# A change to a kernel

A Trainium2 kernel in raw Bass. Each change is traced through the code before it is run; then its result is given, and at the end why.

## The inputs

The reference program's inputs, by name, type and shape:

~~~text
L0_attn_x: float32 [2, 4096, 256]
L0_attn_f_in_proj: float32 [1024, 256]
L0_attn_f_conv_w: float32 [512, 1, 4]
L0_attn_f_conv_b: float32 [512]
L0_attn_f_x_proj: float32 [96, 512]
L0_attn_f_dt_w: float32 [512, 64]
L0_attn_f_dt_b: float32 [512]
L0_attn_f_A_log: float32 [512, 16]
L0_attn_f_D: float32 [512]
L0_attn_f_out_proj: float32 [256, 512]
L0_attn_b_in_proj: float32 [1024, 256]
L0_attn_b_conv_w: float32 [512, 1, 4]
L0_attn_b_conv_b: float32 [512]
L0_attn_b_x_proj: float32 [96, 512]
L0_attn_b_dt_w: float32 [512, 64]
L0_attn_b_dt_b: float32 [512]
L0_attn_b_A_log: float32 [512, 16]
L0_attn_b_D: float32 [512]
L0_attn_b_out_proj: float32 [256, 512]
L0_attn_ln_g: float32 [256]
L0_attn_ln_b: float32 [256]
L0_ffn_w1_w: float32 [1024, 256]
L0_ffn_w1_s: float32 [1024]
L0_ffn_w2_w: float32 [1024, 256]
L0_ffn_w2_s: float32 [1024]
L0_ffn_h1_w: float32 [1024, 1024]
L0_ffn_h1_s: float32 [1024]
L0_ffn_h2_w: float32 [1024, 1024]
L0_ffn_h2_s: float32 [1024]
L0_ffn_w3_w: float32 [256, 1024]
L0_ffn_w3_s: float32 [256]
L0_c: float32 [2, 256]
L0_wmod: float32 [256, 1536]
~~~

## The kernel

This version passes the check below. Parts that the changes do not touch are left out, as marked.

~~~python
from contextlib import ExitStack
import concourse.bass as bass
from concourse import mybir
F32 = mybir.dt.float32
F32R = mybir.dt.float32r
I32 = mybir.dt.int32
ALU = mybir.AluOpType
ACT = mybir.ActivationFunctionType
P = 128
BATCH, SEQ, DM = 2, 4096, 256
DI, DS, DCONV, DTR, DH = 512, 16, 4, 64, 1024
LNK = 5
T = 512
NC = SEQ // T
NCH = BATCH * NC
TS = T // P
KM = DM // P
KI = DI // P
KH = DH // P
HALO = DCONV - 1
B0 = DTR
STEPS = DS * KI
# ... lines 23 to 42 stand in the diff
        self.batch = d % BATCH
        self.step = c + d // BATCH if isinstance(c, int) else c + (d // BATCH)
    def go(self, k):
        return Chunk(self.ps, self.c, self.d + k)
    def number(self):
        return BATCH * self.c + self.d if isinstance(self.c, int) else None
    def first(self):
        return self.number() == 0
    def last(self):
        return self.number() == NCH - 1
    def at(self, per_chunk, off):
        return self.c * (BATCH * per_chunk) + (per_chunk * (NCH * self.ps + self.d) + off)
# ... lines 55 to 57 left out
def wait(eng, sem, value):
    if not (isinstance(value, int) and value <= 0):
        eng.wait_ge(sem, value)
def adaln_mamba_ffn(nc, a, out, yb_dram, x1_dram, b_dram, w_raw):
# ... lines 62 to 65 left out
    with ExitStack() as ctx:
        def sem(name):
            return ctx.enter_context(nc.semaphore(name))
        def sbuf(c, name, shape, dt=F32):
            return c.enter_context(nc.sbuf_tensor(name, shape, dt))
        bank = [ctx.enter_context(nc.psum_tensor(f"bank{i}", [P, T], F32)) for i in range(8)]
        ident = sbuf(ctx, "ident", [P, P])
        cols = sbuf(ctx, "cols", [P, 2, NCOL])
        mod = sbuf(ctx, "mod", [P, 12, BATCH])
        gain = sbuf(ctx, "gain", [P, 4, BATCH, DM])
        norm_c = sbuf(ctx, "norm_c", [P, 2, TS])
        fcol = sbuf(ctx, "fcol", [P, 4, KH])
        s_raw = sem("w_raw")
        setup(nc, sbuf, a, bank, ident, cols, mod, gain, norm_c, fcol, w_raw, s_raw)
        S = {n: sem(n) for n in SEM_NAMES}
        for ps in range(2):
# ... lines 82 to 88 stand in the diff
def setup(nc, sbuf, a, bank, ident, cols, mod, gain, norm_c, fcol, w_raw, s_raw):
    with ExitStack() as c:
        ct = sbuf(c, "ct", [P, KM, BATCH])
        cs = sbuf(c, "cs", [P, KM, BATCH])
        cbc = sbuf(c, "cbc", [P, KM, BATCH, P])
        wmod = sbuf(c, "wmod", [P, KM, 6 * DM])
        lng = sbuf(c, "lng", [P, 3, DM])
        rows = sbuf(c, "rows", [P, BATCH, 6, DM])
        ones = sbuf(c, "ones", [P, P])
        sgn = sbuf(c, "sgn", [P, BATCH, DM])
        mag = sbuf(c, "mag", [P, BATCH, DM])
# ... lines 100 to 104 left out
        def _(sp):
            sp.dma_start(ct[:, :, :], a["cT"].rearrange("(k p) b -> p k b", p=P)).then_inc(s_in, 16)
            sp.dma_start(wmod[:, :, :], a["wmod"].rearrange("(k p) n -> p k n", p=P)).then_inc(s_in, 16)
            sp.dma_start(cols[:, 0, :], a["b_cols"]).then_inc(s_in, 16)
            sp.dma_start(cols[:, 1, :], a["f_cols"]).then_inc(s_in, 16)
            sp.dma_start(fcol[:, :, :], a["ffn_cols"]).then_inc(s_in, 16)
            for i, name in enumerate(("ln_g", "ln_b", "w3_s")):
                sp.dma_start(lng[:, i, :], a[name].partition_broadcast(P)).then_inc(s_in, 16)
        @block.gpsimd
        def _(pool):
            pool.memset(ident[:, :], 0.0).then_inc(s_pool, 1)
# ... lines 116 to 122 left out
        def _(act):
# ... lines 124 to 126 left out
            act.activation(cs[:, :, :], ct[:, :, :], ACT.Silu).then_inc(s_silu, 1)
            for d in range(2):
                act.activation(cols[:, d, COL_A:], cols[:, d, COL_A:], ACT.Exp).then_inc(s_a, 1)
        @block.tensor
        def _(pe):
            pe.wait_ge(s_silu, 1)
            for j in range(12):
                for k in range(KM):
                    last = pe.matmul(bank[0][:, 2 * j:2 * j + 2], wmod[:, k, j * P:(j + 1) * P], cs[:, k, :],
                                     start=(k == 0), stop=(k == KM - 1))
            last.then_inc(s_pe, 1)
            pe.wait_ge(s_v, 1)
            for b in range(BATCH):
                for j in range(3):
                    for k in range(KM):
                        last = pe.matmul(bank[1 + 3 * b + j][:, :], cbc[:, k, b, :],
                                         wmod[:, k, 2 * j * DM:2 * (j + 1) * DM], start=(k == 0), stop=(k == KM - 1))
            last.then_inc(s_pe, 1)
        @block.vector
        def _(dve):
# ... lines 147 to 153 left out
            for k in range(KM):
                for b in range(BATCH):
                    last = dve.tensor_scalar(cbc[:, k, b, :], ones[:, :], cs[:, k, b:b + 1], None, ALU.mult)
# ... lines 157 to 169 left out
            for part in (2, 5):
# ... lines 171 to 175 left out
                step(dve.tensor_tensor(g, sgn[:, :, :], mag[:, :, :], ALU.mult))
            for b in range(BATCH):
                ga, gb = rows[:, b, 2, :], rows[:, b, 5, :]
                step(dve.scalar_tensor_tensor(out=gain[:, 0, b, :], in0=ga, scalar=0.25, in1=lng[:, 0, :],
                                              op0=ALU.mult, op1=ALU.mult))
                step(dve.tensor_scalar(t0[:, b, :], rows[:, b, 1, :], 1.0, None, ALU.add))
                step(dve.tensor_tensor(gain[:, 1, b, :], ga, t0[:, b, :], ALU.mult))
                step(dve.tensor_tensor(t0[:, b, :], rows[:, b, 0, :], lng[:, 1, :], ALU.add))
                step(dve.tensor_tensor(gain[:, 2, b, :], ga, t0[:, b, :], ALU.mult))
                step(dve.tensor_tensor(gain[:, 3, b, :], gb, lng[:, 2, :], ALU.mult))
# ... lines 186 to 195 stand in the diff
            return c.enter_context(nc.sbuf_tensor(f"{w}{name}", shape, F32))
        w_in = sb("w_in", [P, KM, 2 * DI])
        w_x = sb("w_x", [P, KI, DTR + 2 * DS])
        w_dt = sb("w_dt", [DTR, DI])
        w_out = sb("w_out", [P, KI, DM])
        diag = sb("diag", [P, KI * DCONV, P])
        xin = sb("xin", [P, TS, DM])
        xn = sb("xn", [P, TS, DM])
        stat = sb("stat", [P, TS, 6])
        mv = sb("mv", [P, TS, 4])
        hT = sb("hT", [P, KM, T])
        xpre = sb("xpre", [P, KI, T + HALO])
        halo = sb("halo", [P, BATCH, KI, HALO])
        xi = sb("xi", [P, BATCH, KI, T])
# ... lines 210 to 212 left out
        dbB = sb("dbB", [P, T])
        Ct = sb("Ct", [P, BATCH, TS, DS])
        Bs = sb("Bs", [P, 2, BP, T])
        dBx = sb("dBx", [P, 2, KI, T])
        h = sb("h", [P, 2, KI, T])
        state = sb("state", [P, BATCH, DS, KI])
        acc = sb("acc", [P, BATCH, TS, DI])
        ysb = sb("ysb", [P, BATCH, TS, DM])
        if not reverse:
            ybt = sb("ybt", [P, TS, DM])
            xres = sb("xres", [P, TS, DM])
            dst = sb("dst", [P, TS, 6])
            dmv = sb("dmv", [P, TS, 4])
            mva = sb("mva", [P, BATCH, TS, 4])
            mvb = sb("mvb", [P, BATCH, TS, 4])
# ... lines 228 to 245 stand in the diff
        def wait_drained(eng, ch, i):
            b, k = job(ch, i)
            eng.wait_ge(drain[b], k + 1)
        def wait_free(eng, ch, i):
            b, k = job(ch, i)
            wait(eng, drain[b], k)
        def schedule(eng, body, flush, prologue):
            prologue(Chunk(ps, 0, 0))
            for d in range(BATCH):
                body(Chunk(ps, 0, d))
# ... lines 256 to 261 left out
        def has(ch, k):
            return ch.number() is None or 0 <= ch.number() + k < NCH
        @block.sync
        def _(sp):
            for dst, src in ((w_in[:, :, :], a[w + "in_projT"].rearrange("(k p) n -> p k n", p=P)),
# ... lines 267 to 269 left out
                sp.dma_start(dst, src).then_inc(S["w_in"], 16)
            def load_x(ch):
                wait(sp, S["ln"], ch.at(LNK, 0))
                sp.dma_start(xin[:, :, :], x_v[ch.batch, ch.time(reverse)]).then_inc(S["x_in"], 16)
            def store_b(ch):
                wait_drained(sp, ch, J_B)
                sp.dma_start(b_dram[ch.batch], dbB[B0:B0 + DS, :]).then_inc(S["b_st"], 16)
            def load_b(ch, j):
                wait(sp, S["dbx"], ch.at(DS, BP * (j - 1)))
                if j == 0:
                    sp.sem_inc(S["go"], 1)
                    sp.wait_ge(S["b_st"], ch.at(16, 16))
                sp.dma_start(Bs[:, j % 2, :, :], b_dram[ch.batch, BP * j:BP * (j + 1), :].partition_broadcast(P)
                             ).then_inc(b_in[j % 2], 16)
            def load_join(ch):
                f = Chunk(0, ch.c, ch.d)
                wait(sp, S["comb"], f.at(CBK, 0))
                sp.dma_start(ybt[:, :, :], yb_v[ch.batch, ch.time(False)]).then_inc(S["yb_in"], 16)
                sp.dma_start(xres[:, :, :], x_v[ch.batch, ch.time(False)]).then_inc(S["xr_in"], 16)
            def store_x1(ch):
# ... lines 290 to 296 stand in the diff
                load_x(ch.go(1))
                store_b(ch)
                load_b(ch, 0)
                load_b(ch, 1)
            def body(ch):
                if has(ch, 2):
# ... lines 303 to 316 left out
            def flush(ch):
# ... lines 318 to 321 left out
                    load_join(ch)
                    store_x1(ch)
                sp.wait_ge(S["y_out"], ch.at(16, 16))
            schedule(sp, body, flush, prologue)
        @block.tensor
        def _(pe):
# ... lines 328 to 353 stand in the diff
                        if k == 0:
                            if m == 0:
# ... lines 356 to 369 stand in the diff
                        if half == 0:
# ... lines 371 to 380 stand in the diff
                    if g == AT_Y[m]:
                        if m == 0:
                            pe.wait_ge(S["stt"], ch.at(STEPS, STEPS))
                        turn(J_Y[m], lambda s: acc[:, q, s, m * P:(m + 1) * P], m, ch)
                for i in range(2):
                    r = g - AT_OUT[i]
                    if 0 <= r < 4:
# ... lines 388 to 400 stand in the diff
                wait(pe, S["stt"], ch.at(STEPS, TS * s + t - 1))
                for m in range(KI):
                    mm = pe.transpose(HT[t % 2][:, m * P:(m + 1) * P], h[:, s % 2, m, t * P:(t + 1) * P], ident[:, :])
                mm.then_inc(S["ht_fill"], 1)
            def body(ch):
                for s in range(DS):
                    for t in range(TS):
                        if s:
                            turn_h(ch, s - 1, t)
                        elif has(ch, -1):
# ... lines 411 to 415 left out
            def prologue(ch):
                pe.wait_ge(S["w_in"], 64 * (ps + 1))
                pe.wait_ge(S["init"], SINIT * (ps + 1))
                for g in range(STEPS):
                    front(ch, g)
            def flush(ch):
                for t in range(TS):
                    turn_h(ch, DS - 1, t)
                for g in range(STEPS):
                    tail(ch, g)
            schedule(pe, body, flush, prologue)
        @block.scalar
        def _(act):
            def front(ch, g):
                q = ch.batch
# ... lines 431 to 439 stand in the diff
                        if m == 0:
                            wait(act, S["halo"], ch.at(2, -2))
                            act.wait_ge(S["init"], SINIT * (ps + 1))
# ... lines 443 to 516 stand in the diff
                    decay(ch, k)
                    front(ch, STEPS + k)
                    if has(ch, -1):
                        tail(ch.go(-1), k)
                    if has(ch, 1):
                        front(ch.go(1), k)
                    silu(ch, k)
# ... lines 524 to 532 stand in the diff
            schedule(act, body, flush, prologue)
        @block.gpsimd
        def _(pool):
            def norm(ch):
                pool.wait_ge(S["ln"], ch.at(LNK, 2))
                pool.tensor_tensor(mv[:, :, 2], mv[:, :, 1], norm_c[:, 0, :], ALU.add).then_inc(S["ln"], 1)
                pool.wait_ge(S["ln"], ch.at(LNK, 3))
# ... lines 540 to 552 stand in the diff
                pool.wait_ge(S["comb"], f.at(CBK, 4))
                pool.tensor_tensor(dmv[:, :, 3], dmv[:, :, 2], norm_c[:, 1, :], ALU.pow).then_inc(S["comb"], 1)
            def body(ch):
                q = ch.batch
                for s in range(DS):
# ... lines 558 to 562 left out
                    wait(pool, S["scan"], ch.at(STEPS, KI * (s - 1)))
                    pool.tensor_tensor(dBx[:, s % 2, :, :], u[:, q, :, :],
                                       Bs[:, (s // BP) % 2, s % BP, :].unsqueeze(1).broadcast_to((P, KI, T)),
                                       ALU.mult).then_inc(S["dbx"], 1)
                    if s == 4 and not reverse and has(ch, -2):
# ... lines 568 to 577 stand in the diff
                norm(ch.go(1))
            def flush(ch):
                if not reverse:
                    join(ch.go(-1))
                gate(ch)
# ... lines 583 to 586 left out
        def _(dve):
            def norm(ch, slot):
                if slot == 11:
                    dve.wait_ge(S["x_in"], ch.at(16, 16))
                    wait(dve, S["ln"], ch.at(LNK, 0))
                    for s in range(TS):
                        ins = dve.bn_stats(stat[:, s, :], xin[:, s, :])
                    ins.then_inc(S["ln"], 1)
                if slot == 12:
                    if not reverse:
                        wait(dve, S["kept"], Chunk(0, ch.c, ch.d).at(1, 0))
                        dve.sem_inc(S["go"], 1)
                    dve.wait_ge(S["ln"], ch.at(LNK, 1))
                    dve.sem_inc(S["go"], 1)
                    for s in range(TS):
                        ins = dve.bn_aggr(mv[:, s, 0:2], stat[:, s, :])
# ... lines 603 to 610 stand in the diff
                                                ALU.subtract, ALU.mult)
                    ins.then_inc(S["ln"], 1)
            def keep_moments(ch):
                f = Chunk(0, ch.c, ch.d)
                if has(ch, -1):
                    q = ch.go(-1).batch
                    dve.wait_ge(S["kept"], f.at(1, 0))
                    dve.tensor_copy(mvb[:, q, :, :], mva[:, q, :, :]).then_inc(S["moved"], 1)
                if has(ch, 1):
                    dve.wait_ge(S["ln"], ch.go(1).at(LNK, 4))
                    wait(dve, S["moved"], f.at(1, 0))
# ... lines 622 to 640 stand in the diff
                f = Chunk(0, ch.c, ch.d)
                def after(k):
                    dve.wait_ge(S["comb"], f.at(CBK, k))
# ... lines 644 to 651 stand in the diff
                    after(1)
                    for s in range(TS):
                        ins = dve.bn_stats(dst[:, s, :], y[:, s, :])
                    ins.then_inc(S["comb"], 1)
                if slot == 2:
                    after(2)
                    dve.sem_inc(S["go"], 1)
# ... lines 659 to 661 left out
                if slot == 3:
                    after(3)
                    dve.tensor_scalar(dmv[:, :, 2], dmv[:, :, 1], 1 / 16, EPS, ALU.mult, ALU.add).then_inc(S["comb"], 1)
# ... lines 665 to 670 left out
                if slot == 6:
                    after(6)
                    dve.tensor_tensor(y, y, gains(0), ALU.mult).then_inc(S["comb"], 1)
# ... lines 674 to 680 left out
                if slot == 7:
                    after(8)
                    dve.tensor_tensor(ybt[:, :, :], ybt[:, :, :], gains(1), ALU.mult).then_inc(S["comb"], 1)
                if slot == 8:
                    after(9)
                    dve.tensor_tensor(y, y, ybt[:, :, :], ALU.add).then_inc(S["comb"], 1)
                if slot == 9:
                    after(10)
                    dve.tensor_tensor(y, y, xres[:, :, :], ALU.add).then_inc(S["comb"], 1)
                if slot == 10:
                    after(11)
                    dve.tensor_tensor(y, y, gains(2), ALU.add).then_inc(S["comb"], 1)
            def scan(ch, s, m):
                q = ch.batch
                k = KI * s + m
                if m == 0:
                    wait(dve, S["ht_fill"], ch.at(STEPS, TS * (s - 1)))
# ... lines 698 to 704 stand in the diff
                dve.tensor_copy(state[:, ch.batch, s, :], h[:, s % 2, :, END]).then_inc(S["save"], 1)
            def weigh(ch, s, t):
                q = ch.batch
                dve.wait_ge(S["ht_fill"], ch.at(STEPS, TS * s + t + 1))
                scale = Ct[:, q, t, s:s + 1]
                if s == 0:
                    if t == 0:
                        wait_drained(dve, ch, J_C)
                    dve.tensor_scalar(acc[:, q, t, :], HT[t % 2][:, :], scale, None, ALU.mult).then_inc(S["stt"], 1)
                else:
                    dve.wait_ge(S["stt"], ch.at(STEPS, TS * (s - 1) + t + 1))
                    dve.scalar_tensor_tensor(out=acc[:, q, t, :], in0=HT[t % 2][:, :], scalar=scale,
                                             in1=acc[:, q, t, :], op0=ALU.mult, op1=ALU.add).then_inc(S["stt"], 1)
# ... lines 718 to 736 left out
            def prologue(ch):
                dve.wait_ge(S["w_in"], 64 * (ps + 1))
                for k in range(KI * DCONV):
                    ins = dve.tensor_scalar(diag[:, k, :], ident[:, :], cv[:, COL_CW + k:COL_CW + k + 1], None, ALU.mult)
                ins.then_inc(S["init"], 1)
                dve.memset(halo[:, :, :, :], 0.0).then_inc(S["init"], 1)
                dve.memset(state[:, :, :, :], 0.0).then_inc(S["init"], 1)
                dve.wait_ge(S["init"], SINIT * (ps + 1))
# ... lines 745 to 752 left out
            def flush(ch):
# ... lines 754 to 758 left out
                if not reverse:
# ... lines 760 to 763 left out
                    dve.tensor_copy(mvb[:, ch.batch, :, :], mva[:, ch.batch, :, :]).then_inc(S["moved"], 1)
# ... lines 765 to 768 left out
def ffn(nc, sem, sbuf, bank, ident, mod, gain, norm_c, fcol, w_raw, s_raw, x1_v, out_v):
# ... lines 770 to 773 left out
    NBK = 6
# ... lines 775 to 777 left out
    with ExitStack() as c:
# ... lines 779 to 784 left out
        xn = sbuf(c, "xn2", [P, TS, DM])
# ... lines 786 to 788 left out
        hT = sbuf(c, "hT2", [P, 2, KM, T], F32R)
# ... lines 790 to 803 left out
        S = {n: c.enter_context(nc.semaphore("f_" + n)) for n in
             ("x_in0", "x_in1", "ln", "go", "fin", "o_out", "hi", "lo", "ones", "w_hi", "w_odd", "odd_pe",
              *(f"w_in{i}" for i in range(len(weights))),
              *(f"fill{i}" for i in range(NBK)), *(f"drain{i}" for i in range(NBK)))}
        fill = [S[f"fill{i}"] for i in range(NBK)]
        drain = [S[f"drain{i}"] for i in range(NBK)]
# ... lines 810 to 822 left out
        def wait_filled(eng, ch, i):
            b, k = job(ch, i)
            eng.wait_ge(fill[b], k + 1)
        def wait_drained(eng, ch, i):
            b, k = job(ch, i)
            eng.wait_ge(drain[b], k + 1)
        def wait_free(eng, ch, i):
            b, k = job(ch, i)
            wait(eng, drain[b], k)
# ... lines 832 to 842 left out
        def _(sp):
            def load(ch):
                if ch.number() is None or ch.number() >= BATCH:
                    sp.wait_ge(S["fin"], ch.go(-BATCH).at(2, 2))
                sp.dma_start(x1[:, ch.batch, :, :], x1_v[ch.batch, ch.time(False)]).then_inc(S[f"x_in{ch.batch}"], 16)
            def body(ch):
                if not ch.last():
                    load(ch.go(1))
                sp.wait_ge(S["fin"], ch.at(2, 2))
                sp.sem_inc(S["go"], 1)
                sp.dma_start(out_v[ch.batch, ch.time(False)], ot[:, :, :]).then_inc(S["o_out"], 16)
            load(Chunk(0, 0, 0))
            sp.wait_ge(s_raw, 16 * len(weights))
            for i, (dst, name) in enumerate(weights):
                sp.dma_start(dst[:, :, :].bitcast(F32), w_raw[name].rearrange("(k p) n -> p k n", p=P)
                             ).then_inc(S[f"w_in{i}"], 16)
            schedule(sp, body)
            sp.wait_ge(S["o_out"], 16 * NCH)
        @block.tensor
        def _(pe):
            def program(one_pass):
# ... lines 864 to 867 left out
                def layer(ch, i, wt, m, src, kn, first_tile):
                    wait_free(pe, ch, i)
                    for k in range(kn):
                        if first_tile is not None:
                            pe.wait_ge(S["lo"], tile(ch, first_tile + k) + 1)
                        for half in range(2):
                            mm = product(bank[job(ch, i)[0]][:, :], wt[:, k, m * P:(m + 1) * P], src[:, half, k, :],
                                         k == 0 and half == 0, k == kn - 1 and half == 1)
                    mm.then_inc(fill[job(ch, i)[0]], 1)
                def turn(ch):
                    pe.wait_ge(S["ln"], ch.at(FLN, 5))
                    for k in range(KM):
                        b = job(ch, F_LN + k)[0]
                        wait_free(pe, ch, F_LN + k)
                        for s in range(TS):
                            mm = pe.transpose(bank[b][:, s * P:(s + 1) * P], xn[:, s, k * P:(k + 1) * P], ident[:, :])
                        mm.then_inc(fill[b], 1)
                def body(ch):
# ... lines 886 to 894 left out
                    for i in range(2):
                        b = job(ch, F_3 + i)[0]
                        wait_free(pe, ch, F_3 + i)
                        for s in range(2):
                            tok = slice((2 * i + s) * P, (2 * i + s + 1) * P)
                            for k in range(KH):
                                if i == 0 and s == 0:
                                    pe.wait_ge(S["lo"], tile(ch, X_H2 + k) + 1)
                                for half in range(2):
                                    mm = product(bank[b][:, s * DM:(s + 1) * DM], ga[:, half, k, tok], w3[:, k, :],
                                                 k == 0 and half == 0, k == KH - 1 and half == 1)
                        mm.then_inc(fill[b], 1)
# ... lines 907 to 910 left out
            pe.matmul(bank[7][0:1, 0:len(pieces)], ones[:, :], odd[:, :], start=True, stop=True).then_inc(S["odd_pe"], 1)
# ... lines 912 to 918 left out
        def _(act):
            def evacuate(ch, i, j, dst, func, **args):
                b = job(ch, i)[0]
                wait_filled(act, ch, i)
                act.activation(dst, bank[b][:, :], func, **args).then_inc(S["hi"], 1)
                wait(act, S["lo"], tile(ch, j) + 1 - XR)
                act.activation(raw[:, j % XR, :], bank[b][:, :], func, **args).then_inc(drain[b], 1)
            def norm_out(ch):
                q = ch.batch
                for k in range(KM):
                    evacuate(ch, F_LN + k, X_LN + k, hT[:, 0, k, :], ACT.Identity, bias=mod[:, 6 + k, q:q + 1],
                             scale=mod[:, 8 + k, q:q + 1])
# ... lines 931 to 959 left out
        def _(pool):
            def norm(ch):
                pool.wait_ge(S["ln"], ch.at(FLN, 2))
                pool.tensor_tensor(mv[:, :, 3], mv[:, :, 1], norm_c[:, 0, :], ALU.add).then_inc(S["ln"], 1)
                pool.wait_ge(S["ln"], ch.at(FLN, 3))
                pool.tensor_tensor(mv[:, :, 2], mv[:, :, 3], norm_c[:, 1, :], ALU.pow).then_inc(S["ln"], 1)
# ... lines 966 to 968 left out
        def _(dve):
            def norm(ch):
                q = ch.batch
                dve.wait_ge(S[f"x_in{q}"], ch.step * 16 + 16)
                wait(dve, S["ln"], ch.at(FLN, -1))
                for s in range(TS):
                    ins = dve.bn_stats(stat[:, s, :], x1[:, q, s, :])
                ins.then_inc(S["ln"], 1)
                dve.wait_ge(S["ln"], ch.at(FLN, 1))
                dve.sem_inc(S["go"], 1)
                for s in range(TS):
                    ins = dve.bn_aggr(mv[:, s, 0:2], stat[:, s, :])
                ins.then_inc(S["ln"], 1)
                dve.wait_ge(S["ln"], ch.at(FLN, 4))
                if not ch.first():
                    for k in range(KM):
                        wait_filled(dve, ch.go(-1), F_LN + k)
                for s in range(TS):
                    ins = dve.tensor_scalar(xn[:, s, :], x1[:, q, s, :], mv[:, s, 0:1], mv[:, s, 2:3],
                                            ALU.subtract, ALU.mult)
                ins.then_inc(S["ln"], 1)
# ... lines 990 to 992 left out
                dve.tensor_tensor(dst[:, 1], raw[:, j % XR, :], dst[:, 0].bitcast(F32), ALU.subtract).then_inc(S["lo"], 1)
# ... lines 994 to 1004 left out
                        wait(dve, S["lo"], tile(ch, X_12 + m) + 1 - XR)
# ... lines 1006 to 1076 left out
~~~

## The check

Each version is built for the chip and then run in the instruction-level simulator with its race detector on. The run must end, and the outputs must be finite and agree with the reference within bounds. A version can fail by a data race, a semaphore race, a deadlock, NaN or inf, wrong values, a read of memory that it has not written, or a refusal by the build. The simulator fills memory that was never written with NaN and refuses most reads of bytes that still belong to an earlier tile.

## Change 1, to the kernel above

~~~diff
--- before.py
+++ after.py
@@ -23,20 +23,26 @@
 EPS = 1e-5
 COL_CW, COL_CB, COL_DTB, COL_D, COL_A = 0, 16, 20, 24, 28
 NCOL = COL_A + KI * DS
-J_LN, J_X, J_Y, J_CONV, J_OUT, J_B, J_C, J_DT, J_Z = 0, (2, 3, 6, 7), (4, 5, 8, 9), 10, 14, 16, 17, 18, 22
-JOBS = 26
-TAIL = [*J_Y, J_OUT, J_OUT + 1]
-FRONT = [i for i in range(JOBS) if i not in TAIL]
-PASS_JOBS = NCH * JOBS
-AT_LN, AT_X, AT_Y, AT_CONV, AT_OUT = (0, 1), (3, 5, 10, 12), (7, 9, 14, 16), (17, 21, 25, 29), (33, 37)
-AT_B, AT_C, AT_DT, AT_Z = 41, 45, (48, 49, 51, 52), (54, 56, 58, 60)
+J_LN, J_X, J_Y, J_CONV = (0, 1), (2, 3, 5, 6), (4, 7, 8, 10), (9, 11, 12, 13)
+AT_LN, AT_X, AT_Y, AT_CONV = (0, 1), (5, 7, 10, 12), (9, 14, 15, 18), (17, 21, 25, 29)
+J_OUT, J_B, J_C, J_DT, J_Z = (14, 21), 15, 16, (17, 18, 19, 20), (22, 23, 24, 25)
+AT_OUT, AT_B, AT_C, AT_DT, AT_Z = (33, 49), 37, 41, (44, 45, 46, 48), (53, 55, 57, 59)
+NFB = 3
+BANK = (0, 1, 2, 0, 1, 2, 0, 1, 2, 0, 1, 1, 2, 0, 1, 2, 0, 1, 2, 0, 1, 2, 0, 1, 2, 0)
+TAIL = [*J_Y, *J_OUT]
+FRONT = [i for i in range(len(BANK)) if i not in TAIL]
+NDA = 3
+SLOT = [k % NDA for k in range(STEPS - 1)] + [1]
 ACT_LAG, DVE_LAG = 6, 2
-AT_SILU = (AT_CONV[1] + DCONV + ACT_LAG, AT_CONV[3] + DCONV + ACT_LAG)
-AT_EXP = AT_DT[3] + ACT_LAG + 1
-AT_LNP, AT_ADD = AT_EXP + 1, AT_EXP
+AT_SILU = tuple(p + DCONV - 1 + ACT_LAG + 2 for p in AT_CONV)
+AT_EXP = (AT_DT[1] + ACT_LAG + 1, AT_DT[3] + ACT_LAG + 1)
+AT_LNP = tuple(p + 1 for p in AT_EXP)
+AT_ADD = (AT_EXP[0] + 2, AT_EXP[1] + 1)
 BP = 4
 CBK = 12
 SINIT = 3
+def since_slot(k):
+    return next(n for n in range(1, STEPS) if SLOT[(k - n) % STEPS] == SLOT[k])
 class Chunk:
     def __init__(self, ps, c, d):
         self.ps, self.c, self.d = ps, c, d
@@ -82,7 +88,7 @@
             mamba_pass(nc, ps, a, bank, ident, cols, mod, gain, norm_c, x_v, yb_v, x1_v, b_dram, S)
         ffn(nc, sem, sbuf, bank, ident, mod, gain, norm_c, fcol, w_raw, s_raw, x1_v, out_v)
 SEM_NAMES = [
-    "w_in", "init", "go", "x_in", "ln", "fill0", "fill1", "drain0", "drain1", "halo", "xi", "z", "sp_exp", "sp_ln",
+    "w_in", "init", "go", "x_in", "ln", "fill0", "fill1", "fill2", "drain0", "drain1", "drain2", "halo", "xi", "z", "sp_exp", "sp_ln",
     "dt_done", "u_ready", "b_st", "b_in0", "b_in1", "da", "dbx", "scan", "save", "ht_fill", "stt", "gate", "y_out",
     "yb_in", "xr_in", "comb", "kept", "moved",
 ]
@@ -186,10 +192,10 @@
 def mamba_pass(nc, ps, a, bank, ident, cols, mod, gain, norm_c, x_v, yb_v, x1_v, b_dram, S):
     reverse = ps == 0
     w = "b_" if reverse else "f_"
-    FB, DA, HT = bank[0:2], bank[2:6], bank[6:8]
+    FB, DA, HT = bank[0:NFB], bank[NFB:NFB + NDA], bank[NFB + NDA:]
     flip = slice(None, None, -1) if reverse else slice(None)
     END = 0 if reverse else T - 1
-    fill, drain = (S["fill0"], S["fill1"]), (S["drain0"], S["drain1"])
+    fill, drain = [S[f"fill{i}"] for i in range(NFB)], [S[f"drain{i}"] for i in range(NFB)]
     b_in = (S["b_in0"], S["b_in1"])
     with ExitStack() as c:
         def sb(name, shape):
@@ -228,18 +234,18 @@
         block = c.enter_context(nc.Block())
         cv = cols[:, ps, :]
         def job(ch, i):
+            b = BANK[i]
+            front_jobs, tail_jobs = ([k for k in jobs if BANK[k] == b] for jobs in (FRONT, TAIL))
+            nf, nt = len(front_jobs), len(tail_jobs)
+            fronts_before, tails_before = (sum(k < i for k in jobs) for jobs in (front_jobs, tail_jobs))
             if i in TAIL:
-                if ch.last():
-                    base, off = 0, PASS_JOBS - len(TAIL) + TAIL.index(i)
-                elif ch.number() == NCH - 2:
-                    base, off = 0, PASS_JOBS - 2 * len(TAIL) + TAIL.index(i)
-                else:
-                    base, off = ch.c, JOBS * ch.d + 2 * len(FRONT) + i
-            elif ch.first() or ch.number() == 1:
-                base, off = 0, len(FRONT) * ch.number() + FRONT.index(i)
-            else:
-                base, off = ch.c, JOBS * ch.d + 2 * (len(FRONT) - JOBS) + i
-            return i % 2, base * JOBS + ((off - i % 2) // 2 + PASS_JOBS // 2 * ps)
+                if ch.number() is not None and ch.number() >= NCH - 2:
+                    n = ch.number() * nt + tails_before + NCH * nf
+                    return b, n + ps * NCH * (nf + nt)
+                return b, ch.at(nf + nt, tails_before + 2 * nf + fronts_before)
+            if ch.number() is not None and ch.number() < 2:
+                return b, ch.number() * nf + fronts_before + ps * NCH * (nf + nt)
+            return b, ch.at(nf + nt, fronts_before - 2 * nt + tails_before)
         def wait_filled(eng, ch, i):
             b, k = job(ch, i)
             eng.wait_ge(fill[b], k + 1)
@@ -290,7 +296,7 @@
                 sp.wait_ge(S["comb"], Chunk(0, ch.c, ch.d).at(CBK, CBK))
                 sp.dma_start(x1_v[ch.batch, ch.time(False)], ysb[:, ch.batch, :, :]).then_inc(S["y_out"], 16)
             def store_y(ch):
-                wait_drained(sp, ch, J_OUT + 1)
+                wait_drained(sp, ch, J_OUT[1])
                 sp.dma_start(yb_v[ch.batch, ch.time(True)], ysb[:, ch.batch, :, :]).then_inc(S["y_out"], 16)
             def prologue(ch):
                 load_x(ch)
@@ -328,26 +334,26 @@
             def turn(i, src, m, ch):
                 wait_free(pe, ch, i)
                 for s in range(TS):
-                    mm = pe.transpose(FB[i % 2][:, s * P:(s + 1) * P], src(s), ident[:, :])
-                mm.then_inc(fill[i % 2], 1)
+                    mm = pe.transpose(FB[BANK[i]][:, s * P:(s + 1) * P], src(s), ident[:, :])
+                mm.then_inc(fill[BANK[i]], 1)
             def part(ch, i, k, kn, lhsT, rhs, rows=P):
                 if k == 0:
                     wait_free(pe, ch, i)
-                mm = pe.matmul(FB[i % 2][0:rows, :], lhsT, rhs, start=(k == 0), stop=(k == kn - 1))
+                mm = pe.matmul(FB[BANK[i]][0:rows, :], lhsT, rhs, start=(k == 0), stop=(k == kn - 1))
                 if k == kn - 1:
-                    mm.then_inc(fill[i % 2], 1)
+                    mm.then_inc(fill[BANK[i]], 1)
             def front(ch, g):
                 q = ch.batch
                 for k in range(KM):
                     if g == AT_LN[k]:
                         if k == 0:
                             pe.wait_ge(S["ln"], ch.at(LNK, LNK))
-                        turn(J_LN + k, lambda s: xn[:, s, k * P:(k + 1) * P], k, ch)
+                        turn(J_LN[k], lambda s: xn[:, s, k * P:(k + 1) * P], k, ch)
                 for m in range(KI):
                     k = g - AT_X[m]
                     if 0 <= k < KM:
                         if m == 0:
-                            wait_drained(pe, ch, J_LN + k)
+                            wait_drained(pe, ch, J_LN[k])
                         part(ch, J_X[m], k, KM, w_in[:, k, m * P:(m + 1) * P], hT[:, k, :])
                     k = g - AT_CONV[m]
                     if 0 <= k < DCONV:
@@ -356,14 +362,14 @@
                                 pe.wait_ge(S["halo"], ch.at(2, 1))
                             wait_drained(pe, ch, J_X[m])
                         o = HALO - k if reverse else k
-                        part(ch, J_CONV + m, k, DCONV, diag[:, m * DCONV + k, :], xpre[:, m, o:o + T])
+                        part(ch, J_CONV[m], k, DCONV, diag[:, m * DCONV + k, :], xpre[:, m, o:o + T])
                     if g == AT_DT[m]:
-                        part(ch, J_DT + m, 0, 1, w_dt[:, m * P:(m + 1) * P], dbB[0:DTR, :])
+                        part(ch, J_DT[m], 0, 1, w_dt[:, m * P:(m + 1) * P], dbB[0:DTR, :])
                     k = g - AT_Z[m]
                     if 0 <= k < KM:
-                        part(ch, J_Z + m, k, KM, w_in[:, k, (KI + m) * P:(KI + m + 1) * P], hT[:, k, :])
+                        part(ch, J_Z[m], k, KM, w_in[:, k, (KI + m) * P:(KI + m + 1) * P], hT[:, k, :])
                     if g == AT_B + m:
-                        pe.wait_ge(S["xi"], ch.at(2, m // 2 + 1))
+                        pe.wait_ge(S["xi"], ch.at(KI, m + 1))
                         part(ch, J_B, m, KI, w_x[:, m, 0:B0 + DS], xi[:, q, m, :], B0 + DS)
                 for half in range(2):
                     if g == AT_C + half:
@@ -371,10 +377,10 @@
                             wait_free(pe, ch, J_C)
                         for s in (2 * half, 2 * half + 1):
                             for k in range(KI):
-                                mm = pe.matmul(FB[J_C % 2][:, s * DS:(s + 1) * DS], xi[:, q, k, s * P:(s + 1) * P],
+                                mm = pe.matmul(FB[BANK[J_C]][:, s * DS:(s + 1) * DS], xi[:, q, k, s * P:(s + 1) * P],
                                                w_x[:, k, B0 + DS:], start=(k == 0), stop=(k == KI - 1))
                         if half == 1:
-                            mm.then_inc(fill[J_C % 2], 1)
+                            mm.then_inc(fill[BANK[J_C]], 1)
             def tail(ch, g):
                 q = ch.batch
                 for m in range(KI):
@@ -388,13 +394,13 @@
                         if r == 0:
                             if i == 0:
                                 pe.wait_ge(S["gate"], ch.at(1, 1))
-                            wait_free(pe, ch, J_OUT + i)
+                            wait_free(pe, ch, J_OUT[i])
                         s = 2 * i + r // 2
                         for k in (0, 1) if r % 2 == 0 else (2, 3):
-                            mm = pe.matmul(FB[i][:, (r // 2) * DM:(r // 2 + 1) * DM], z[:, q, k, s * P:(s + 1) * P],
+                            mm = pe.matmul(FB[BANK[J_OUT[i]]][:, (r // 2) * DM:(r // 2 + 1) * DM], z[:, q, k, s * P:(s + 1) * P],
                                            w_out[:, k, :], start=(k == 0), stop=(k == KI - 1))
                         if r == 3:
-                            mm.then_inc(fill[i], 1)
+                            mm.then_inc(fill[BANK[J_OUT[i]]], 1)
             def turn_h(ch, s, t):
                 if t == 0:
                     pe.wait_ge(S["scan"], ch.at(STEPS, KI * (s + 1)))
@@ -431,9 +437,9 @@
                 g -= ACT_LAG
                 for k in range(KM):
                     if g == AT_LN[k]:
-                        wait_filled(act, ch, J_LN + k)
-                        act.activation(hT[:, k, :], FB[k][:, :], ACT.Identity, bias=mod[:, k, q:q + 1],
-                                       scale=mod[:, 2 + k, q:q + 1]).then_inc(drain[k], 1)
+                        wait_filled(act, ch, J_LN[k])
+                        act.activation(hT[:, k, :], FB[BANK[J_LN[k]]][:, :], ACT.Identity, bias=mod[:, k, q:q + 1],
+                                       scale=mod[:, 2 + k, q:q + 1]).then_inc(drain[BANK[J_LN[k]]], 1)
                 lo = 0 if reverse else HALO
                 for m in range(KI):
                     if g == AT_X[m] + KM - 1:
@@ -443,74 +449,77 @@
                             act.copy(xpre[:, :, T:] if reverse else xpre[:, :, 0:HALO],
                                      halo[:, q, :, :]).then_inc(S["halo"], 1)
                         wait_filled(act, ch, J_X[m])
-                        act.copy(xpre[:, m, lo:lo + T], FB[J_X[m] % 2][:, :]).then_inc(drain[J_X[m] % 2], 1)
+                        act.copy(xpre[:, m, lo:lo + T], FB[BANK[J_X[m]]][:, :]).then_inc(drain[BANK[J_X[m]]], 1)
                         if m == KI - 1:
-                            wait_drained(act, ch, J_X[KI - 2])
-                            wait_drained(act, ch, J_X[KI - 1])
+                            for i in range(KI):
+                                wait_drained(act, ch, J_X[i])
                             act.wait_ge(S["halo"], ch.at(2, 1))
                             act.copy(halo[:, q, :, :], xpre[:, :, 0:HALO] if reverse else xpre[:, :, T:]
                                      ).then_inc(S["halo"], 1)
                     if g == AT_CONV[m] + DCONV - 1:
-                        if m == 0:
-                            wait(act, S["gate"], ch.at(1, -1))
-                        wait_filled(act, ch, J_CONV + m)
-                        act.activation(xi[:, q, m, :], FB[m % 2][:, :], ACT.Identity,
-                                       bias=cv[:, COL_CB + m:COL_CB + m + 1]).then_inc(drain[m % 2], 1)
+                        wait_filled(act, ch, J_CONV[m])
+                        b = BANK[J_CONV[m]]
+                        act.activation(u[:, q, m, :], FB[b][:, :], ACT.Identity,
+                                       bias=cv[:, COL_CB + m:COL_CB + m + 1]).then_inc(drain[b], 1)
                     if g == AT_Z[m] + KM - 1:
-                        wait_filled(act, ch, J_Z + m)
-                        act.copy(z[:, q, m, :], FB[m % 2][:, :]).then_inc(drain[m % 2], 1)
+                        wait_filled(act, ch, J_Z[m])
+                        b = BANK[J_Z[m]]
+                        act.copy(z[:, q, m, :], FB[b][:, :]).then_inc(drain[b], 1)
                 if g == AT_B + KI - 1:
                     wait(act, S["b_st"], ch.at(16, 0))
                     wait_filled(act, ch, J_B)
-                    act.copy(dbB[0:B0 + DS, :], FB[J_B % 2][0:B0 + DS, :]).then_inc(drain[J_B % 2], 1)
+                    act.copy(dbB[0:B0 + DS, :], FB[BANK[J_B]][0:B0 + DS, :]).then_inc(drain[BANK[J_B]], 1)
                 if g == AT_C + 1:
                     wait(act, S["stt"], ch.at(STEPS, -STEPS))
                     wait_filled(act, ch, J_C)
-                    act.copy(Ct[:, q, :, :], FB[J_C % 2][:, 0:TS * DS].rearrange("p (t s) -> p t s", s=DS)
-                             ).then_inc(drain[J_C % 2], 1)
+                    act.copy(Ct[:, q, :, :], FB[BANK[J_C]][:, 0:TS * DS].rearrange("p (t s) -> p t s", s=DS)
+                             ).then_inc(drain[BANK[J_C]], 1)
                 for m in range(KI):
                     if g == AT_DT[m]:
-                        wait_filled(act, ch, J_DT + m)
+                        wait_filled(act, ch, J_DT[m])
                         bias = cv[:, COL_DTB + m:COL_DTB + m + 1]
-                        act.activation(u[:, q, m, :], FB[m % 2][:, :], ACT.Abs, bias=bias)
-                        act.activation(dt[:, q, m, :], FB[m % 2][:, :], ACT.Relu, bias=bias).then_inc(drain[m % 2], 1)
-                if g + ACT_LAG == AT_EXP:
-                    wait_drained(act, ch, J_DT + KI - 2)
-                    wait_drained(act, ch, J_DT + KI - 1)
-                    act.activation(u[:, q, :, :], u[:, q, :, :], ACT.Exp, scale=-1.0).then_inc(S["sp_exp"], 1)
-                if g + ACT_LAG == AT_LNP:
-                    act.wait_ge(S["sp_exp"], ch.at(1, 1))
-                    act.activation(u[:, q, :, :], u[:, q, :, :], ACT.Ln, bias=1.0).then_inc(S["sp_ln"], 1)
-            def silu(ch, g):
+                        b = BANK[J_DT[m]]
+                        act.activation(u[:, q, m, :], FB[b][:, :], ACT.Abs, bias=bias)
+                        act.activation(dt[:, q, m, :], FB[b][:, :], ACT.Relu, bias=bias).then_inc(drain[b], 1)
                 for half in range(2):
                     m = 2 * half
-                    if g == AT_SILU[half]:
+                    o = u[:, q, m:m + 2, :]
+                    if g + ACT_LAG == AT_EXP[half]:
+                        for i in (m, m + 1):
+                            wait_drained(act, ch, J_DT[i])
+                        act.activation(o, o, ACT.Exp, scale=-1.0).then_inc(S["sp_exp"], 1)
+                    if g + ACT_LAG == AT_LNP[half]:
+                        act.wait_ge(S["sp_exp"], ch.at(2, half + 1))
+                        act.activation(o, o, ACT.Ln, bias=1.0).then_inc(S["sp_ln"], 1)
+            def silu(ch, g):
+                for m in range(KI):
+                    if g == AT_SILU[m]:
                         if has(ch, 1):
                             xi_silu(ch.go(1), m)
-                        for i in (m, m + 1):
-                            wait_drained(act, ch, J_Z + i)
-                        o = z[:, ch.batch, m:m + 2, :]
+                        wait_drained(act, ch, J_Z[m])
+                        o = z[:, ch.batch, m, :]
                         act.activation(o, o, ACT.Silu).then_inc(S["z"], 1)
             def xi_silu(ch, m):
-                for i in (m, m + 1):
-                    wait_drained(act, ch, J_CONV + i)
-                o = xi[:, ch.batch, m:m + 2, :]
-                act.activation(o, o, ACT.Silu).then_inc(S["xi"], 1)
+                if m == 0:
+                    wait(act, S["gate"], ch.at(1, -1))
+                wait_drained(act, ch, J_CONV[m])
+                act.activation(xi[:, ch.batch, m, :], u[:, ch.batch, m, :], ACT.Silu).then_inc(S["xi"], 1)
             def tail(ch, g):
                 for i in range(2):
                     if g == AT_OUT[i] + 3 + ACT_LAG:
                         if i == 0:
                             wait(act, S["y_out"], ch.at(16, -16))
-                        wait_filled(act, ch, J_OUT + i)
-                        act.activation(ysb[:, ch.batch, 2 * i:2 * i + 2, :], FB[i][:, :].rearrange("p (s n) -> p s n", s=2),
-                                       ACT.Tanh, scale=0.5).then_inc(drain[i], 1)
+                        wait_filled(act, ch, J_OUT[i])
+                        b = BANK[J_OUT[i]]
+                        act.activation(ysb[:, ch.batch, 2 * i:2 * i + 2, :], FB[b][:, :].rearrange("p (s n) -> p s n", s=2),
+                                       ACT.Tanh, scale=0.5).then_inc(drain[b], 1)
             def decay(ch, k):
                 s, m = divmod(k, KI)
                 if k == 0:
-                    act.wait_ge(S["dt_done"], ch.at(1, 1))
-                wait(act, S["scan"], ch.at(STEPS, k - 3))
+                    act.wait_ge(S["dt_done"], ch.at(2, 2))
+                wait(act, S["scan"], ch.at(STEPS, k - since_slot(k) + 1))
                 col = COL_A + m * DS + s
-                act.activation(DA[k % 4][:, :], dt[:, ch.batch, m, :], ACT.Exp, scale=cv[:, col:col + 1]
+                act.activation(DA[SLOT[k]][:, :], dt[:, ch.batch, m, :], ACT.Exp, scale=cv[:, col:col + 1]
                                ).then_inc(S["da"], 1)
             def body(ch):
                 for k in range(STEPS):
@@ -524,9 +533,9 @@
             def prologue(ch):
                 for g in range(STEPS):
                     front(ch, g)
-                    for half in range(2):
-                        if g == AT_SILU[half]:
-                            xi_silu(ch, 2 * half)
+                    for m in range(KI):
+                        if g == AT_SILU[m]:
+                            xi_silu(ch, m)
             def flush(ch):
                 for g in range(STEPS):
                     tail(ch, g)
@@ -540,13 +549,13 @@
                 pool.tensor_tensor(mv[:, :, 3], mv[:, :, 2], norm_c[:, 1, :], ALU.pow).then_inc(S["ln"], 1)
             def make_u(ch):
                 q = ch.batch
-                pool.wait_ge(S["dt_done"], ch.at(1, 1))
+                pool.wait_ge(S["dt_done"], ch.at(2, 2))
                 pool.tensor_tensor(u[:, q, :, :], dt[:, q, :, :], xi[:, q, :, :], ALU.mult).then_inc(S["u_ready"], 1)
             def gate(ch):
                 q = ch.batch
-                pool.wait_ge(S["z"], ch.at(2, 2))
-                wait_drained(pool, ch, J_Y[2])
-                wait_drained(pool, ch, J_Y[3])
+                pool.wait_ge(S["z"], ch.at(KI, KI))
+                for m in range(KI):
+                    wait_drained(pool, ch, J_Y[m])
                 pool.tensor_tensor(z[:, q, :, :], z[:, q, :, :], xi[:, q, :, :], ALU.mult).then_inc(S["gate"], 1)
             def join(ch):
                 f = Chunk(0, ch.c, ch.d)
@@ -568,10 +577,10 @@
                         join(ch.go(-2))
                     if s == 5 and has(ch, -1):
                         gate(ch.go(-1))
+                    if s == DS - 1 and has(ch, 2):
+                        norm(ch.go(2))
                     if s == DS - 1 and has(ch, 1):
                         make_u(ch.go(1))
-                    if s == DS - 1 and has(ch, 2):
-                        norm(ch.go(2))
             def prologue(ch):
                 norm(ch)
                 make_u(ch)
@@ -603,8 +612,8 @@
                     ins.then_inc(S["ln"], 1)
                 if slot == 15:
                     if not ch.first():
-                        wait_filled(dve, ch.go(-1), J_LN)
-                        wait_filled(dve, ch.go(-1), J_LN + 1)
+                        wait_filled(dve, ch.go(-1), J_LN[0])
+                        wait_filled(dve, ch.go(-1), J_LN[1])
                     dve.wait_ge(S["ln"], ch.at(LNK, 4))
                     for s in range(TS):
                         ins = dve.tensor_scalar(xn[:, s, :], xin[:, s, :], mv[:, s, 0:1], mv[:, s, 3:4],
@@ -622,19 +631,22 @@
                     dve.tensor_copy(mva[:, ch.go(1).batch, :, :], mv[:, :, :]).then_inc(S["kept"], 1)
             def front(ch, g):
                 q = ch.batch
-                if g == AT_ADD:
-                    wait_drained(dve, ch, J_DT + KI - 2)
-                    wait_drained(dve, ch, J_DT + KI - 1)
-                    dve.wait_ge(S["sp_ln"], ch.at(1, 1))
-                    dve.tensor_tensor(dt[:, q, :, :], dt[:, q, :, :], u[:, q, :, :], ALU.add).then_inc(S["dt_done"], 1)
+                for half in range(2):
+                    m = 2 * half
+                    if g == AT_ADD[half]:
+                        for i in (m, m + 1):
+                            wait_drained(dve, ch, J_DT[i])
+                        dve.wait_ge(S["sp_ln"], ch.at(2, half + 1))
+                        dve.tensor_tensor(dt[:, q, m:m + 2, :], dt[:, q, m:m + 2, :], u[:, q, m:m + 2, :], ALU.add
+                                          ).then_inc(S["dt_done"], 1)
             def tail(ch, g):
                 q = ch.batch
                 for m in range(KI):
                     if g == AT_Y[m] + DVE_LAG:
                         wait_filled(dve, ch, J_Y[m])
                         dve.scalar_tensor_tensor(out=xi[:, q, m, :], in0=xi[:, q, m, :],
-                                                 scalar=cv[:, COL_D + m:COL_D + m + 1], in1=FB[J_Y[m] % 2][:, :],
-                                                 op0=ALU.mult, op1=ALU.add).then_inc(drain[J_Y[m] % 2], 1)
+                                                 scalar=cv[:, COL_D + m:COL_D + m + 1], in1=FB[BANK[J_Y[m]]][:, :],
+                                                 op0=ALU.mult, op1=ALU.add).then_inc(drain[BANK[J_Y[m]]], 1)
             def join(ch, slot):
                 q = ch.batch
                 y = ysb[:, q, :, :]
@@ -644,8 +656,8 @@
                 def gains(i):
                     return gain[:, i, q, :].unsqueeze(1).broadcast_to((P, TS, DM))
                 if slot == 0:
-                    wait_drained(dve, ch, J_OUT)
-                    wait_drained(dve, ch, J_OUT + 1)
+                    wait_drained(dve, ch, J_OUT[0])
+                    wait_drained(dve, ch, J_OUT[1])
                     dve.wait_ge(S["yb_in"], f.at(16, 16))
                     dve.tensor_tensor(y, y, ybt[:, :, :], ALU.add).then_inc(S["comb"], 1)
                 if slot == 1:
@@ -698,7 +710,7 @@
                     wait(dve, S["save"], ch.at(DS, s - 1))
                     dve.wait_ge(S["dbx"], ch.at(DS, s + 1))
                 dve.wait_ge(S["da"], ch.at(STEPS, k + 1))
-                dve.tensor_tensor_scan(h[:, s % 2, m, flip], DA[k % 4][:, flip], dBx[:, s % 2, m, flip],
+                dve.tensor_tensor_scan(h[:, s % 2, m, flip], DA[SLOT[k]][:, flip], dBx[:, s % 2, m, flip],
                                        state[:, q, s, m:m + 1], ALU.mult, ALU.add).then_inc(S["scan"], 1)
             def keep_state(ch, s):
                 dve.wait_ge(S["scan"], ch.at(STEPS, KI * (s + 1)))
~~~

### Trace

**Step 1. The diff, hunk by hunk.**
- Constants: job numbers become tuples; `BANK` maps 26 jobs to 3 front banks; `SLOT` is a 3-slot decay ring with step 63 in slot 1; new `AT_*` positions; `since_slot`.
- `SEM_NAMES`: adds `fill2` and `drain2`.
- `mamba_pass` head: FB = banks 0-2, DA = 3-5, HT = 6-7.
- `job`: per-bank counts of fills and drains.
- `store_y`: waits for `J_OUT[1]`.
- PE `turn`, `part`, `front`, `tail`: banks from `BANK`; B waits for `xi` per m.
- ACT `front`: conv result goes to `u`; exp/ln in halves; silu per m into `xi`; decay uses `SLOT`.
- Pool: `dt_done` 2 per chunk, `z` KI per chunk; `norm(ch.go(2))` moves before `make_u`.
- DVE: dt add in halves; `SLOT` in the scan; new job names.

**Step 2. Do the job numbers follow PE's issue order?** Sorted by position: 0@0, 1@1, 2@5, 3@7, 4@9, 5@10, 6@12, 7@14, 8@15, 9@17, 10@18, 11@21, 12@25, 13@29, 14@33, 15@37, 16@41, 17@44, 18@45, 19@46, 20@48, 21@49, 22@53, 23@55, 24@57, 25@59. The order is monotone and `BANK` has 26 entries. CONV0 (17-20, bank 0) overlaps Y3 at 18 (bank 1), which is another bank. No two open groups share a bank.

**Step 3. Are the counts in `job` right?** Tail(n) runs beside front(n+2), so a tail job is preceded on its bank by (n+2)·nf + n·nt + the earlier ones. `ch.at(nf + nt, tails_before + 2 * nf + fronts_before)` gives exactly that. Fronts subtract 2·nt, fronts of chunks 0 and 1 have no tails, and tails of 14 and 15 come after all 16·nf fronts. `ps * NCH * (nf + nt)` carries the second pass. Bank 0 starts with job 0, k=0: no wait, then fill 1, drain 1; job 3 has k=1. Drain increments from ACT and DVE on one bank are serialised, since every fill first waits for the previous drain. The numbering holds.

**Step 4. The decay ring.** `SLOT[60..63]` = 0,1,2,1. `since_slot(0)`=4, so the wait is for scan -3, meaning step 60 of the previous chunk is done. `since_slot(1)`=2 waits for scan 63 of the previous chunk. For 2 it is 4, for 3 it is 3, and for 63 it is 2 (step 61, slot 1). Each wait value k-n+1 covers precisely the last reader of that bank. ACT never waits for a scan that needs its own later decay, so there is no cycle here.

**Step 5. `u` as the landing place of the conv.** In body(ch), ACT writes `u` for ch+1 first at k = 17+3+6 = 26. The last reader of that batch's `u` is Pool's dBx of ch-1. By k=26, `decay` has waited for scans of ch, and those waited for `dbx` ≥ 16·ch+1, so the reader is finished. `xi_silu` reads `u[m]` after `wait_drained(act, ch, J_CONV[m])`. The later `Abs` into `u[m]` waits for a DT fill that PE issues after the B matmuls, which waited for `pe.wait_ge(S["xi"], ch.at(KI, m + 1))`. That overwrite is ordered.

**Step 6. `xi`, gate and z.** `xi_silu` at k=28 waits `S["gate"]` for chunk ch-1. Pool's gate at s=5 needs Y3, drained by DVE at position 20. DVE's scan of s=5 needs the dBx of s=5, issued before the gate. No loop of waits appears. The silus of z at 28, 32, 36 and 40 follow the copies (last at 66, which is k=2 of the body). Four increments match `ch.at(KI, KI)`.

**Step 7. The softplus halves.** DT evacuations lie at 50, 51, 52, 54. Exp is at 52 and 55, Ln at 53 and 56, the adds at 54 and 56. Exp waits for drains, Ln for count half+1, and the adds for both, with 2 counts per chunk. ACT's Ln at 56 follows decay 56, which needs only scan 53. This closes.

**Step 8. Who orders the DT matmul behind the write of `dbB`?** The reader is `part(ch, J_DT[m], 0, 1, w_dt[:, m * P:(m + 1) * P], dbB[0:DTR, :])`. The writer is ACT's `act.copy(dbB[0:B0 + DS, :], FB[BANK[J_B]][0:B0 + DS, :]).then_inc(drain[BANK[J_B]], 1)`. No explicit `wait_drained(pe, ch, J_B)` stands in PE's `front`, so only the `wait_free` inside `part` can help.
- Before: J_B = 16 and J_DT+0 = 18 were both on bank 0 with nothing between them on it. `wait_free` of DT0 thus waited for the drain of B, which is the copy into `dbB`.
- After: J_B = 15, `BANK[15]` = 2; J_C = 16, bank 0; `J_DT[0]` = 17, `BANK[17]` = 1. DT0 waits for `drain1`, whose preceding job is 14 (OUT0), or 11 (CONV1) for chunks 0 and 1. Neither is B.
- DT1 is job 18 on bank 2, so its `wait_free` does cover B, but it is issued after DT0.

**Step 9. Could another PE wait before DT0 imply it?** The C matmuls wait for bank 0, whose previous job is 13 (CONV3), drained before B was even filled. The `xi` ≥ 4 wait comes before the last B matmul, so it cannot include the evacuation of B. In a body, the `turn_h` at g=44 (s=11, t=0) waits for scan ≥ 64·ch+44. That implies decay 43 only, while ACT copies B in its trip 37+3+6 = 46. The `stt` waits depend on DVE and reach no further along ACT. Lines 411-415 are left out, but they stand in the body and cannot order the prologue, whose printed loop is just `front(ch, g)`.

**Step 10. The prologue by hand.** For chunk 0, PE issues B at 37-40 (inc fill2), C at 41-42 (inc fill0), then DT0 at 44. DT0's condition, CONV1 drained, is already met. ACT waits for fill2 and then copies 96 partitions × 512 columns into `dbB`. Nothing orders DT0's read after this copy. The Trainium skill's overview says engines run in parallel and synchronise only through semaphores. If PE is early, the first read meets unwritten `dbB` (NaN); in later chunks it meets the old chunk's values.

**Step 11. Remaining places, briefly.** `hT` is protected by `wait_drained(pe, ch, J_LN[k])` for both k, and each conv by `wait_drained(pe, ch, J_X[m])`. `store_b` waits explicitly for J_B. Moving Pool's `norm` forward adds no printed wait on `make_u`. OUT1 in bank 2 precedes Z0, and PE matmuls complete in order, so z is not overwritten early.

**Step 12. Weighing.** The fault is a read-after-write on SBUF `dbB` between PE's DT0 matmul and ACT's copy, unordered in every chunk including the prologue. It is certain as a missing order on every schedule. Whether NaN is actually read depends on the time of the C matmuls against the copy. The race detector is expected to report it as a data race, ahead of NaN or an unwritten read.

Verdict before the run: it fails with a data race (chance of passing: 5 in 100).

### Result

The version failed with a data race.

~~~text
RaceCondition: Single-core race (core 0)
READ(b_dbB) without proper synchronization with prior op WRITE(b_dbB) which is Activation instruction #25, but this READ is only synchronized with Activation instructions through #24.
Prior Instruction I-3640 : ACT TensorCopy wait:S[fill2]>=4 out=[dt.float32@b_dbB_set:[[512, 80], [1, 512]]] in=[dt.float32@bank2_set:[[512, 80], [1, 512]]]  update:S[drain2]++1
Current Instruction I-461 :  PE Matmult wait:S[drain1]>=2 out=[dt.float32@bank1_set:[[512, 128], [1, 512]]] in=[dt.float32@b_dbB_set:[[512, 64], [1, 512]], dt.float32@b_w_dt_set:[[512, 64], [1, 128]]] start_tensor_calc=True stop_tensor_calc=True tile_size=(64, 128) tile_position=(0, 0)  update:S[fill1]++1
~~~

## Trying a fix

Steps 8 to 10 found this fault. The PE Matmult waiting for drain1>=2 is DT0 of chunk 0; the ACT TensorCopy waiting for fill2>=4 is the copy of B into dbB. DT0 needs its own wait for J_B's drain.

~~~diff
--- before.py
+++ after.py
@@ -365,4 +365,6 @@
                         part(ch, J_CONV[m], k, DCONV, diag[:, m * DCONV + k, :], xpre[:, m, o:o + T])
                     if g == AT_DT[m]:
+                        if m == 0:
+                            wait_drained(pe, ch, J_B)
                         part(ch, J_DT[m], 0, 1, w_dt[:, m * P:(m + 1) * P], dbB[0:DTR, :])
                     k = g - AT_Z[m]
~~~

PE now waits for drain2 past B before DT0, and DT1 to DT3 follow in program order. No count changes. DT1 at 45 already waited for the same drain through bank 2, so the new edge comes one position earlier: ACT trip 46 needs only scan 43, which does not need PE beyond 44. The main risk is a hidden fault in left-out loop bodies, such as where SP stores after the later OUT1. Chance of passing: 84 in 100.

The patched version passed the check.

The run confirms that DT0's wait for `J_B` removes the race and that the check passes; the patched version was not run on a chip. It cures the fault and keeps all of change 1, giving up DT0 overtaking the copy of B. No printed line shows another place to mend.

"needs only scan 43" is false: trip 46 also waits for B's fill and, after the first chunk, for `b_st`. That scan 43 needs no later PE work is a guess at DVE's left-out loop body.

## Why change 1 failed

The deciding rule comes from the Trainium skill's architecture page: engines run in parallel and are ordered only by semaphores. Before the change B and the first dt job were neighbours on bank 0, so the wait that freed the bank was also the wait for the copy into `dbB`. A chip could therefore read unwritten or old `dbB` in the failing version; not run.

The trace in hindsight. The forecast was right, and by the real cause. Step 8 decided it by finding that `BANK` parts B's bank from DT0's; steps 9 and 10 ruled out the other printed waits and placed the fault in the prologue, where the run reported it.

Step 10 is false in "copies 96 partitions × 512 columns": `B0 + DS` is 64 + 16 = 80, as the message prints. The race is unaffected.

Step 9 named lines 411-415 as left out and rested the prologue case on its printed loop. Step 12's "unordered in every chunk" goes further: for the chunks that a body feeds it rests on those left-out lines, and the message shows only chunk 0.

Step 11's "adds no printed wait on `make_u`" does not hold if it means that `make_u` waits for nothing more. Pool now issues `norm(ch.go(2))` first, so `make_u(ch.go(1))` stands behind the two `ln` waits in `norm`. The patched version ended with that order. The result settles which fault is reported first; whether NaN would be read was not run. The patched version supports the ring, job counts and deadlock closures of steps 3 to 7 in the simulator only.

To carry over. When jobs are renumbered or spread over more PSUM banks, list each SBUF buffer whose accesses on two engines were ordered only by a bank-reuse wait, and check that the later access is still ordered after the earlier one, by its own wait or through a chain of others.
